# A change to a kernel

A Trainium2 kernel in Tile for eight cores. Each change is traced through the code before it is run; then its result is given, and at the end why.

## The inputs

From the reference program:

~~~python
kernel_name = 'mk_xattn_seq_d1_seqx_r4_71cd49'
_drawn_inputs = setup_float32
def setup_float32(seed: int=0):
    np.random.seed(seed)
    _w = jnp.asarray
    def _rec_inputs():
        import jax
        import jax.numpy as jnp
        _rk = jax.random.key(0)
        x = -0.000125 + 0.9999 * jax.random.normal(jax.random.fold_in(_rk, 1), (16, 112, 512), jnp.float32)
        _lenS = 112 - jax.random.randint(jax.random.fold_in(_rk, 7), (16,), 0, max(1, 112 // 4) + 1, jnp.int32)
        _lenS2 = 375 - jax.random.randint(jax.random.fold_in(_rk, 8), (16,), 0, max(1, 375 // 4) + 1, jnp.int32)
        _ctx_1024P = jax.random.normal(jax.random.fold_in(_rk, 11), (16, 16, 256), jnp.float32)
        _ctx_1024c = jax.random.dirichlet(jax.random.fold_in(_rk, 511), 0.3 * jnp.ones((16,), jnp.float32), (16, 375))
        _ctx_1024t = jnp.einsum('bsk,bkd->bsd', _ctx_1024c, _ctx_1024P)
        _ctx_1024t = _ctx_1024t * jax.lax.rsqrt(jnp.mean(jnp.square(_ctx_1024t)) + 1e-12) * 0.953939
        ctx_1024 = 4.13588e-05 + 0.999923 * (_ctx_1024t + 0.3 * jax.random.normal(jax.random.fold_in(_rk, 611), (16, 375, 256), jnp.float32))
        return (x, ctx_1024)
    x, ctx_1024 = _rec_inputs()
    def _L0_xattn_setup():
        import jax, jax.numpy as jnp
        import numpy as np
        EPS = 1e-06
        def _rmsnorm(x, w):
            var = jnp.mean(jnp.square(x), axis=-1, keepdims=True)
            return x * jax.lax.rsqrt(var + EPS) * w
        key = jax.random.key(0)
        ks = jax.random.split(key, 6)
        B, N, M = (4, 1024, 512)
        d_model, memory_dim = (512, 256)
        hidden_states = jax.random.normal(ks[0], (B, N, d_model), dtype=jnp.float32)
        memory = jax.random.normal(ks[1], (B, M, memory_dim), dtype=jnp.float32)
        W_mem = jax.random.normal(ks[2], (d_model, memory_dim), dtype=jnp.float32) / np.sqrt(memory_dim)
        W_gate = jax.random.normal(ks[3], (d_model, 2 * d_model), dtype=jnp.float32) / np.sqrt(2 * d_model)
        b_gate = jax.random.normal(ks[4], (d_model,), dtype=jnp.float32) * 0.01
        norm_w = jnp.ones((d_model,), dtype=jnp.float32)
        return {'hidden_states': hidden_states, 'memory': memory, 'W_mem': W_mem, 'W_gate': W_gate, 'b_gate': b_gate, 'norm_w': norm_w}
    _L0_xattn_all = _L0_xattn_setup()
    _L0_xattn_in = {k: v for k, v in _L0_xattn_all.items() if k in ('W_mem', 'W_gate', 'b_gate', 'norm_w')}
    del _L0_xattn_all
    return {'x': x, 'ctx_1024': ctx_1024, 'L0_xattn_W_mem': _L0_xattn_in['W_mem'], 'L0_xattn_W_gate': _L0_xattn_in['W_gate'], 'L0_xattn_b_gate': _L0_xattn_in['b_gate'], 'L0_xattn_norm_w': _L0_xattn_in['norm_w']}
def setup_float32(seed=0):
    import zlib
    import numpy as np
    out = dict(_drawn_inputs(seed))
    spreads = {'L0_xattn_norm_w': (1.0, 0.2)}
    factors = {'L0_xattn_b_gate': 50.776}
    for name, (base, spread) in spreads.items():
        noise = np.random.default_rng([zlib.crc32(name.encode()), seed]).standard_normal(out[name].shape)
        drawn = base * np.exp(spread * noise) if base else spread * noise
        out[name] = jnp.asarray(drawn.astype(out[name].dtype))
    for name, factor in factors.items():
        out[name] = (out[name] * factor).astype(out[name].dtype)
    return out
def setup_inputs():
    return {k: jnp.asarray(v).astype(jnp.bfloat16) for k, v in setup_float32(0).items()}
~~~

## The kernel

This version passes the check below.

~~~python
from concourse import mybir
from concourse.libnrt import (
    CoreAddress,
    get_dma_mask_from_physical,
    logical_to_physical_core_id,
)
AF = mybir.ActivationFunctionType
ALU = mybir.AluOpType
AX = mybir.AxisListType
BF = mybir.dt.bfloat16
F32 = mybir.dt.float32
I32 = mybir.dt.int32
SP = mybir.EngineType.SP
POOL = mybir.EngineType.Pool
PE = mybir.EngineType.PE
ACT = mybir.EngineType.Activation
DVE = mybir.EngineType.DVE
NB = 2
N = 112
D = 512
E = 256
M = 375
MP = 125
MT = 3
EPS = 1e-6
FS = D // 8
def input_shard_spec():
    axes = ("core_a", "core_b", "hbm")
    return {
        "x": (axes, None, None),
        "ctx_1024": (axes, None, None),
        "L0_xattn_W_gate": (axes, None),
    }
def kernel(tc, ins, outs):
    nc = tc.nc
    x, mem = ins["x"], ins["ctx_1024"]
    w, wg = ins["L0_xattn_W_mem"], ins["L0_xattn_W_gate"]
    bg, nw = ins["L0_xattn_b_gate"], ins["L0_xattn_norm_w"]
    out = outs[0]
    groups = [list(range(8))]
    with tc.sbuf_pool(name="sb", bufs=1) as sb, tc.psum_pool(name="ps", bufs=1) as ps:
        xn = [sb.tile([N, D], BF, name=f"xn{b}") for b in range(NB)]
        wn = [sb.tile([128, 2, E], BF, name=f"wn{i}") for i in range(2)]
        mn = [sb.tile([MP, MT, E], BF, name=f"mn{b}") for b in range(NB)]
        wgs = sb.tile([FS, 2 * D], BF, name="wgs")
        bgb = sb.tile([N, D], BF, name="bgb")
        nwb = sb.tile([N, D], BF, name="nwb")
        ident = sb.tile([128, 128], BF, name="ident")
        zer = sb.tile([128, D], BF, name="zer")
        epst = sb.tile([128, 1], F32, name="epst")
        mhalf = sb.tile([N, 1], F32, name="mhalf")
        junk = sb.tile([128, 1], F32, name="junk")
        nc.vector.memset(zer[:], 0.0)
        mv = mem.rearrange("b (p t) e -> p b t e", t=MT)
        wv = w.rearrange("(k p) e -> p k e", p=128)
        nc.sync.dma_start(out=xn[0][:], in_=x[0])
        nc.sync.dma_start(out=mn[0][:], in_=mv[:, 0])
        nc.sync.dma_start(out=wn[0][:], in_=wv[:, 0:2])
        nc.sync.dma_start(out=wn[1][:], in_=wv[:, 2:4])
        nc.sync.dma_start(out=wgs[:], in_=wg[:, :])
        nc.sync.dma_start(
            out=bgb[:], in_=bg.rearrange("(o f) -> o f", o=1).broadcast_to([N, D])
        )
        nc.sync.dma_start(out=xn[1][:], in_=x[1])
        nc.sync.dma_start(out=mn[1][:], in_=mv[:, 1])
        nc.sync.dma_start(
            out=nwb[:], in_=nw.rearrange("(o f) -> o f", o=1).broadcast_to([N, D])
        )
        nc.gpsimd.memset(ident[:], 1.0)
        nc.gpsimd.affine_select(
            out=ident[:], in_=ident[:], pattern=[[-1, 128]],
            compare_op=ALU.is_equal, fill=0.0, base=0, channel_multiplier=1,
        )
        nc.vector.memset(epst[:], EPS)
        nc.gpsimd.memset(mhalf[:], -0.5)
        recv = sb.tile([N, 7, NB, D], BF, name="recv")
        mine = [sb.tile([N, D], BF, name=f"mine{b}") for b in range(NB)]
        xT = [sb.tile([128, 4, N], BF, name=f"xT{b}") for b in range(NB)]
        qT = [sb.tile([128, 2, N], BF, name=f"qT{b}") for b in range(NB)]
        mT = [sb.tile([128, 2, M], BF, name=f"mT{b}") for b in range(NB)]
        wT = sb.tile([128, 2, D], BF, name="wT")
        w2T = sb.tile([128, 4, FS], BF, name="w2T")
        part1 = [sb.tile([128, 2, FS], BF, name=f"part1{i}") for i in range(2)]
        partg = sb.tile([128, 2, FS], BF, name="partg")
        full1 = [sb.tile([128, 8, 2, FS], BF, name=f"full1{i}") for i in range(2)]
        fullg = sb.tile([128, 8, 2, FS], BF, name="fullg")
        PT = [sb.tile([MP, MT, N], BF, name=f"PT{b}") for b in range(NB)]
        PTl = sb.tile([MP, N], BF, name="PTl")
        cT = [sb.tile([128, 2, N], BF, name=f"cT{b}") for b in range(NB)]
        def tp():
            return ps.tile([128, 1024], BF, name="tp", tag="tp", bufs=3)
        def mm(shape, name):
            return ps.tile(shape, F32, name=name, tag="mm", bufs=2)
        H = D // 2
        halves = (slice(0, H), slice(H, D))
        g0 = [ps.tile([N, D], F32, name=f"gt0{h}") for h in range(2)]
        g1 = ps.tile([N, D], F32, name="gt1")
        gt = (
            ((halves[0], g0[0][:, 0:H]), (halves[1], g0[1][:, 0:H])),
            ((halves[0], g1[:, 0:H]), (halves[1], g0[0][:, 0:H])),
        )
        def warm(b, n=D):
            nc.tensor.matmul(
                (g0[0], g1, g0[1])[b][:, 0:n], lhsT=zer[:, 0:N], rhs=zer[:, 0:n], start=True, stop=False,
                skip_group_check=True,
            )
        def x_tr(b):
            pt = tp()
            for k in range(4):
                nc.tensor.transpose(
                    pt[:, k * N : (k + 1) * N], xn[b][:, k * 128 : (k + 1) * 128],
                    ident[0:N, 0:N],
                )
            src = pt[:, 0 : 4 * N].rearrange("p (k n) -> p k n", k=4)
            if b == 0:
                for ks in (slice(0, 2), slice(2, 4)):
                    nc.vector.tensor_copy(out=xT[b][:, ks], in_=src[:, ks])
            else:
                nc.vector.tensor_copy(out=xT[b][:], in_=src)
        def q_mm(b):
            qp = (
                mm([128, 2, N], "qp") if b == 0
                else ps.tile([128, 2, N], F32, name="qq", tag="tp", bufs=3)
            )
            for i in range(2):
                for et in range(2):
                    for j in range(2):
                        k = 2 * i + j
                        nc.tensor.matmul(
                            qp[:, et, :], lhsT=wn[i][:, j, et * 128 : (et + 1) * 128],
                            rhs=xT[b][:, k], start=(k == 0 and et == 0),
                            stop=(k == 3 and et == 1), skip_group_check=True,
                        )
            if b == 0:
                nc.vector.tensor_scalar_mul(qT[b][:], qp[:], float(D) ** -0.5)
            else:
                nc.scalar.mul(qT[b][:], qp[:], float(D) ** -0.5)
        def m_tr(b):
            for ets in ((0,), (1,)) if b == 0 else ((0, 1),):
                pt = tp()
                for et in ets:
                    for t in range(MT):
                        nc.tensor.transpose(
                            pt[:, et * 384 + t * 128 : et * 384 + t * 128 + MP],
                            mn[b][:, t, et * 128 : (et + 1) * 128], ident[0:MP, 0:MP],
                        )
                lo, hi = ets[0], ets[-1] + 1
                dst = mT[b][:, lo:hi].rearrange("p e (t m) -> p e t m", t=MT)
                src = pt[:, 0:768].rearrange("p (e t m) -> p e t m", e=2, t=MT)
                yield lambda: nc.vector.tensor_copy(
                    out=dst, in_=src[:, lo:hi, :, 0:MP]
                )
        def w_tr(et):
            pt = tp()
            for k in range(4):
                nc.tensor.transpose(
                    pt[:, k * 128 : (k + 1) * 128],
                    wn[k // 2][:, k % 2, et * 128 : (et + 1) * 128], ident[:],
                )
            return lambda: nc.scalar.mul(wT[:, et, :], pt[:, 0:D], 0.5)
        def wg_tr():
            pt = tp()
            for c in range(8):
                nc.tensor.transpose(
                    pt[:, c * FS : (c + 1) * FS], wgs[:, c * 128 : (c + 1) * 128],
                    ident[0:FS, 0:FS],
                )
            src = pt[:, 0 : 8 * FS].rearrange("p (c f) -> p c f", c=8)
            for i in range(2):
                nc.scalar.copy(part1[i][:], src[:, 2 * i : 2 * i + 2])
            nc.scalar.copy(w2T[:], src[:, 4:8])
        def g_mm():
            gp = mm([128, 2, FS], "gp")
            for et in range(2):
                for k in range(4):
                    nc.tensor.matmul(
                        gp[:, et, :], lhsT=wn[k // 2][:, k % 2, et * 128 : (et + 1) * 128],
                        rhs=w2T[:, k, :], start=(k == 0), stop=(k == 3),
                    )
            nc.scalar.copy(partg[:], gp[:])
        sps, dgs, Ps = {}, {}, {}
        def s_mm(b):
            sps[b] = mm([N, M], "sp")
            for et in range(2):
                nc.tensor.matmul(
                    sps[b][:], lhsT=qT[b][:, et, :], rhs=mT[b][:, et, :],
                    start=(et == 0), stop=(et == 1),
                )
        nmx = [sb.tile([N, 1], F32, name=f"nmx{b}") for b in range(NB)]
        rs = [sb.tile([N, 1], F32, name=f"rs{b}") for b in range(NB)]
        ssum = [sb.tile([N, 1], F32, name=f"ssum{b}") for b in range(NB)]
        def smax(b):
            nc.vector.reduce_max(nmx[b][:], sps[b][:], axis=AX.X, negate=True)
        def sexp(b):
            Ps[b] = sb.tile([N, M], BF, name=f"P{b}")
            nc.scalar.activation(
                Ps[b][:], sps[b][:], AF.Exp, bias=nmx[b][:], scale=1.0,
                accum_out=ssum[b][:],
            )
        def sdiag(b):
            nc.vector.reciprocal(rs[b][:], ssum[b][:])
            dgs[b] = sb.tile([N, N], BF, name=f"dg{b}")
            nc.vector.tensor_scalar_mul(dgs[b][:], ident[0:N, 0:N], rs[b][:])
        def pt_of(b, t):
            return PTl[:] if (b, t) == (0, 2) else PT[b][:, t, :]
        def p_tr(b):
            pp = mm([MP, MT, N], "pp")
            last = ps.tile([MP, N], F32, name="pl", tag="tp", bufs=3) if b == 0 else None
            for t in range(MT):
                nc.tensor.matmul(
                    last[:] if (b, t) == (0, 2) else pp[:, t, :],
                    lhsT=Ps[b][:, t * MP : (t + 1) * MP], rhs=dgs[b][:],
                    start=True, stop=True,
                )
            if b == 0:
                nc.vector.tensor_copy(out=PT[b][:, 0:2], in_=pp[:, 0:2])
                nc.scalar.copy(PTl[:], last[:])
            else:
                nc.scalar.copy(PT[b][:], pp[:])
        def c_mm(b):
            for et in range(2):
                cp = (
                    mm([128, N], "cp") if et == 0
                    else ps.tile([128, N], F32, name="cq", tag="tp", bufs=3)
                )
                for t in range(MT):
                    nc.tensor.matmul(
                        cp[:], lhsT=mn[b][:, t, et * 128 : (et + 1) * 128],
                        rhs=pt_of(b, t), start=(t == 0), stop=(t == MT - 1),
                    )
                nc.scalar.copy(cT[b][:, et, :], cp[:])
        def bias(b, i=0):
            c, g = gt[b][i]
            if b != i:
                nc.vector.tensor_copy(out=g, in_=bgb[:, c])
            else:
                nc.scalar.copy(g, bgb[:, c])
        def gx_mm(b, ks=range(4), sel=(0, 1)):
            for k in ks:
                for c, g in (gt[b][i] for i in sel):
                    nc.tensor.matmul(
                        g, lhsT=xT[b][:, k, :],
                        rhs=full1[k // 2][:, c.start // FS : c.stop // FS, k % 2, :],
                        start=False, stop=False, skip_group_check=True,
                    )
        cxs = ([], [])
        def gate_mm(b, i):
            c, g = gt[b][i]
            for et in range(2):
                nc.tensor.matmul(
                    g, lhsT=cT[b][:, et, :],
                    rhs=fullg[:, c.start // FS : c.stop // FS, et, :],
                    start=False, stop=(et == 1), skip_group_check=True,
                )
        def cx_mm(b, i):
            cx = ps.tile([N, D], F32, name=f"cx{b}", tag="tp", bufs=3)[:, 0:H]
            cxs[b].append(cx)
            for et in range(2):
                nc.tensor.matmul(
                    cx, lhsT=cT[b][:, et, :], rhs=wT[:, et, halves[i]],
                    start=(et == 0), stop=(et == 1),
                )
        th = [sb.tile([N, D], BF, name=f"th{b}") for b in range(NB)]
        gc = [sb.tile([N, D], BF, name=f"gc{b}") for b in range(NB)]
        fu = [sb.tile([N, D], BF, name=f"fu{b}") for b in range(NB)]
        fw = [sb.tile([N, D], BF, name=f"fw{b}") for b in range(NB)]
        sq = [sb.tile([N, D], BF, name=f"sq{b}") for b in range(NB)]
        def tanh(b, i):
            nc.scalar.activation(th[b][:, halves[i]], gt[b][i][1], AF.Tanh, scale=0.5)
        def mix(b, i):
            h = halves[i]
            nc.vector.scalar_tensor_tensor(
                gc[b][:, h], th[b][:, h], 1.0, cxs[b][i], op0=ALU.add, op1=ALU.mult
            )
        def addx(b, i):
            h = halves[i]
            nc.vector.tensor_add(fu[b][:, h], gc[b][:, h], xn[b][:, h])
        ms = sb.tile([N, 1], F32, name="ms")
        rr0 = sb.tile([N, 1], F32, name="rr0")
        def norm_pool():
            nc.vector.tensor_tensor_reduce(
                sq[0][:], fu[0][:], fu[0][:], 1.0 / D, EPS, ALU.mult, ALU.add, ms[:],
            )
            nc.gpsimd.tensor_tensor(rr0[:], ms[:], mhalf[:], op=ALU.pow)
            nc.vector.tensor_mul(fw[0][:], fu[0][:], nwb[:])
        def last0():
            nc.vector.tensor_scalar_mul(mine[0][:], fw[0][:], rr0[:])
        def norm_act(b):
            ss = [sb.tile([N, 1], F32, name=f"ss{b}{i}") for i in range(2)]
            nc.scalar.activation(
                sq[b][:, halves[0]], fu[b][:, halves[0]], AF.Square,
                scale=float(D) ** -0.5, accum_out=ss[0][:],
            )
            nc.vector.tensor_tensor_reduce(
                sq[b][:, halves[1]], fu[b][:, halves[1]], fu[b][:, halves[1]],
                1.0 / D, EPS, ALU.mult, ALU.add, ss[1][:],
            )
            nc.vector.tensor_mul(fw[b][:], fu[b][:], nwb[:])
            rr = sb.tile([N, 1], F32, name=f"rr{b}")
            nc.scalar.activation(
                rr[:], ss[1][:], AF.Abs_reciprocal_sqrt, scale=1.0, bias=ss[0][:]
            )
            nc.vector.tensor_scalar_mul(mine[b][:], fw[b][:], rr[:])
        with tc.manual_schedule(engines={PE, ACT, DVE}):
            nc.scalar.activation(junk[:], epst[:], AF.Exp)
            for i in range(4):
                warm(i % 3)
            x_tr(0)
            warm(0, 256)
            for ev in m_tr(0):
                ev()
            q_mm(0)
            bias(0, 0)
            bias(0, 1)
            wg_tr()
            s_mm(0)
            smax(0)
            w_tr(0)()
            x_tr(1)
            (ev_m1,) = m_tr(1)
            sexp(0)
            ev_m1()
            g_mm()
            pieces = ((full1[0], part1[0]), (full1[1], part1[1]), (fullg, partg))
            with tc.collective(
                replica_groups=groups, shared_outs=[p[0][:] for p in pieces], sems=3
            ) as cg:
                for i, (dst, src) in enumerate(pieces):
                    cg.remote_dma_broadcast_einops(
                        dst[:].rearrange("p r c f -> p r (c f)"),
                        src[:].rearrange("p c f -> p (c f)"),
                        remote_sem=cg.sems[i], repeat="R p f -> S p R f",
                    )
                for i, (dst, src) in enumerate(pieces):
                    cg.wait_inc(cg.sems[i], 16, acquire=[dst[:]])
            q_mm(1)
            gx_mm(0, (0,))
            sdiag(0)
            ev_w1 = w_tr(1)
            p_tr(0)
            ev_w1()
            s_mm(1)
            smax(1)
            gx_mm(0, (1,))
            c_mm(0)
            bias(1, 0)
            sexp(1)
            gx_mm(0, (2, 3))
            gate_mm(0, 0)
            cx_mm(0, 0)
            gate_mm(0, 1)
            cx_mm(0, 1)
            tanh(0, 0)
            tanh(0, 1)
            sdiag(1)
            bias(1, 1)
            p_tr(1)
            gx_mm(1, sel=(0,))
            gx_mm(1, (0,), sel=(1,))
            c_mm(1)
            gx_mm(1, (1, 2, 3), sel=(1,))
            for i in range(2):
                gate_mm(1, i)
                cx_mm(1, i)
            for i in range(2):
                mix(0, i)
            for i in range(2):
                addx(0, i)
            for i in range(2):
                tanh(1, i)
            nc.scalar.activation(junk[:], epst[:], AF.Abs_reciprocal_sqrt)
            norm_pool()
            last0()
            for i in range(2):
                mix(1, i)
            for i in range(2):
                addx(1, i)
            norm_act(1)
        parts = (
            (range(1, 2), range(2, 5, 2), range(5, 7), range(3, 4), range(7, 8)),
            (range(1, 2), range(2, 5, 2), range(5, 7), range(3, 4), range(7, 8)),
        )
        base = (0, len(parts[0]))
        with tc.collective(
            replica_groups=groups, shared_outs=[recv[:]], sems=sum(map(len, parts))
        ) as cc:
            ov = out.rearrange("(r b) n d -> n r b d", b=NB)
            for arm in tc.SwitchCoreId([POOL, SP], n=128):
                rank = arm.logical % 8
                root = arm.logical - rank
                rp = logical_to_physical_core_id(root)
                addr = CoreAddress.from_physical(rp)
                def mask_of(r):
                    return get_dma_mask_from_physical(
                        logical_to_physical_core_id(root + r), rp
                    )
                if rank == 0:
                    cc.wait_entry_barrier(synchronizes=[recv[:]])
                    nc.sync.dma_start(out=ov[:, 0, 0], in_=mine[0][:])
                    for b in range(NB):
                        for g, part in enumerate(parts[b]):
                            rows = slice(part.start, part.stop, part.step)
                            slots = slice(part.start - 1, part.stop - 1, part.step)
                            if b == 0 and 7 in part:
                                nc.sync.dma_start(out=ov[:, 0, 1], in_=mine[1][:])
                            inc = sum(mask_of(r).bit_count() for r in part)
                            cc.wait_inc(
                                cc.sems[base[b] + g], inc,
                                acquire=[recv[:, slots, b, :]],
                            )
                            nc.sync.dma_start(
                                out=ov[:, rows, b], in_=recv[:, slots, b, :]
                            )
                else:
                    for b in range(NB):
                        g = [rank in part for part in parts[b]].index(True)
                        cc.remote_dma(
                            recv[:, rank - 1, b, :], mine[b][:],
                            remote_sem=cc.sems[base[b] + g],
                            pid=addr.pnc, routing_id=addr.rid,
                            dma_engine_mask=mask_of(rank),
                        )
~~~

## The check

Each version is built for the chip and then run in the instruction-level simulator with its race detector on. The run must end, and the outputs must be finite and agree with the reference within bounds. A version can fail by a data race, a semaphore race, a deadlock, NaN or inf, wrong values, a read of memory that it has not written, or a refusal by the build. The simulator fills memory that was never written with NaN and refuses most reads of bytes that still belong to an earlier tile. Tile gives a tile its slot at its first write; tiles of one tag take their slots in the order in which the code first writes them, while other ready work may be reordered; a deadlock over slots is found when the kernel is built. The race detector takes semaphore waits and drains, with what follows from them, as order. Queue order serves between TensorE's matmuls and transposes, except in the row-tile case below; on another engine it does not order a compute instruction's write after an earlier compute instruction's read, whatever the distance. It also counts as data races, when nothing orders them, two engines on one PSUM bank and 32-partition quadrant, reads included; two matmuls from different row tiles of one tiling mode into one bank and quadrant; and two Pool instructions in which different Q7 cores both read or both write the same 16 partitions, the cores being counted from each operand's start partition. A wait on an engine's compute instruction covers its earlier compute instructions. Most reads of SBUF or PSUM bytes last written under another tensor's name are refused, padding included.

## Change 1, to the kernel above

~~~diff
--- before.py
+++ after.py
@@ -1,3 +1,4 @@
+import struct
 from concourse import mybir
 from concourse.libnrt import (
     CoreAddress,
@@ -24,6 +25,10 @@
 MT = 3
 EPS = 1e-6
 FS = D // 8
+XC = 4
+def bf16_floor(v):
+    bits = struct.unpack("<I", struct.pack("<f", v))[0] & 0xFFFF0000
+    return struct.unpack("<f", struct.pack("<I", bits))[0]
 def input_shard_spec():
     axes = ("core_a", "core_b", "hbm")
     return {
@@ -262,7 +267,13 @@
                 )
         th = [sb.tile([N, D], BF, name=f"th{b}") for b in range(NB)]
         gc = [sb.tile([N, D], BF, name=f"gc{b}") for b in range(NB)]
-        fu = [sb.tile([N, D], BF, name=f"fu{b}") for b in range(NB)]
+        fx = [sb.tile([N, XC + D], BF, name=f"fu{b}") for b in range(NB)]
+        fu = [t[:, XC:] for t in fx]
+        rest = EPS * D
+        for i in range(XC):
+            col = bf16_floor(rest**0.5)
+            nc.gpsimd.memset(fx[0][:, i : i + 1], col)
+            rest = max(rest - col * col, 0.0)
         fw = [sb.tile([N, D], BF, name=f"fw{b}") for b in range(NB)]
         sq = [sb.tile([N, D], BF, name=f"sq{b}") for b in range(NB)]
         def tanh(b, i):
@@ -276,13 +287,21 @@
             h = halves[i]
             nc.vector.tensor_add(fu[b][:, h], gc[b][:, h], xn[b][:, h])
         ms = sb.tile([N, 1], F32, name="ms")
+        junkw = sb.tile([N, XC + H], BF, name="junkw")
         rr0 = sb.tile([N, 1], F32, name="rr0")
+        ss00 = sb.tile([N, 1], F32, name="ss00")
+        def square0():
+            nc.scalar.activation(
+                junkw[:], fx[0][:, 0 : XC + H], AF.Square,
+                scale=float(D) ** -0.5, accum_out=ss00[:],
+            )
         def norm_pool():
             nc.vector.tensor_tensor_reduce(
-                sq[0][:], fu[0][:], fu[0][:], 1.0 / D, EPS, ALU.mult, ALU.add, ms[:],
+                sq[0][:, halves[1]], fu[0][:, halves[1]], fu[0][:, halves[1]],
+                1.0 / D, ss00[:], ALU.mult, ALU.add, ms[:],
             )
             nc.gpsimd.tensor_tensor(rr0[:], ms[:], mhalf[:], op=ALU.pow)
-            nc.vector.tensor_mul(fw[0][:], fu[0][:], nwb[:])
+            nc.vector.tensor_mul(fw[0][:], fu[0], nwb[:])
         def last0():
             nc.vector.tensor_scalar_mul(mine[0][:], fw[0][:], rr0[:])
         def norm_act(b):
@@ -295,7 +314,7 @@
                 sq[b][:, halves[1]], fu[b][:, halves[1]], fu[b][:, halves[1]],
                 1.0 / D, EPS, ALU.mult, ALU.add, ss[1][:],
             )
-            nc.vector.tensor_mul(fw[b][:], fu[b][:], nwb[:])
+            nc.vector.tensor_mul(fw[b][:], fu[b], nwb[:])
             rr = sb.tile([N, 1], F32, name=f"rr{b}")
             nc.scalar.activation(
                 rr[:], ss[1][:], AF.Abs_reciprocal_sqrt, scale=1.0, bias=ss[0][:]
@@ -355,6 +374,7 @@
             sdiag(1)
             bias(1, 1)
             p_tr(1)
+            square0()
             gx_mm(1, sel=(0,))
             gx_mm(1, (0,), sel=(1,))
             c_mm(1)
@@ -364,7 +384,6 @@
                 cx_mm(1, i)
             for i in range(2):
                 mix(0, i)
-            for i in range(2):
                 addx(0, i)
             for i in range(2):
                 tanh(1, i)
~~~

### Trace

1. The diff, hunk by hunk.
 - `import struct`: host code only.
 - `XC = 4` and `bf16_floor`: host constants, no memory.
 - `fu` becomes `fx[b]`, shape [112, 516] BF, tile name still `fu{b}`; `fu[b]` is now the view `t[:, XC:]`, 512 columns. Four Pool memsets write `fx[0][:, i : i + 1]`.
 - New tiles `junkw` [112, 260] BF and `ss00` [112, 1] F32. `square0` reads `fx[0][:, 0 : XC + H]`, writes `junkw` and accumulates into `ss00`. `norm_pool` reduces only half 1, with `ss00[:]` where `EPS` was; `fu[0][:]` becomes `fu[0]`.
 - `norm_act`: `fu[b][:]` becomes `fu[b]`.
 - The schedule gains `square0()` after `p_tr(1)`.
 - `mix(0, i)` and `addx(0, i)` merge into one loop.
 - No PSUM tag, collective semaphore or receive slot is altered.

2. The constants. `rest = EPS * D` is 1e-6 * 512 = 5.12e-4. Trip 0: the root is about 0.02263, truncated to a bf16 not above it, and `rest` drops to a small remainder. Trips 1 and 2 each root and truncate that remainder. Trip 3 leaves less still, and `max(..., 0.0)` keeps the argument of the root non-negative. Could a column be NaN? No. A zero remainder gives `bf16_floor(0.0)`, which is 0.0. The squares sum to just under 5.12e-4, and with scale D^-0.5 the accumulated contribution is about 1e-6, the old EPS. The arithmetic idea is sound.

3. The memsets. Each writes one 2-byte column of `fx[0]` at partitions 0..111 from Pool. The columns are disjoint (bytes 0-1, 2-3, 4-5, 6-7), and each starts at a multiple of 2, which the Trainium skill requires for bf16. All four start at partition 0, so the same Q7 core serves the same 16 partitions each time. No Pool race arises. Together they write columns 0..3, and only on `fx[0]`.

4. The view. `fu[b] = t[:, XC:]` starts 8 bytes into the row. `fu[b][:, h]` with `h = slice(0, 256)` covers columns 4..259 of `fx[b]`; with `slice(256, 512)` it covers 260..515. Is there an out-of-bounds access? 4 + 512 = 516, the tile's width, so no. The operand `fu[0]` passed without `[:]` is already an access pattern of [112, 512], matching `fw[0][:]` and `nwb[:]`.

5. Padding of the other batch. Does anything read `fx[1][:, 0:4]`, which no line writes? `norm_act(1)` reads `fu[1][:, halves[0]]`, `fu[1][:, halves[1]]` and `fu[1]`, all from column 4 on. It closes: the four padding columns of batch 1 are never read.

6. Space. Each `fx` row grows by 8 bytes, `junkw` adds 520 bytes and `ss00` 4 bytes, before padding. The growth is small.

7. `square0` itself. Shapes: `junkw` is [112, 260] and the input is 4 + 256 = 260 columns, so they agree. ScalarE reads and writes SBUF, with a bf16 output and an F32 accumulator. `AF.Square` with an immediate scale and `accum_out` is the form already used in `norm_act`. The operands are legal by their forms.

8. Who writes the 260 input columns before `square0` reads them? Columns 0..3 come from the memsets. Columns 4..259 are `fu[0][:, halves[0]]`. Their only writer is `addx(0, 0)`: `nc.vector.tensor_add(fu[b][:, h], gc[b][:, h], xn[b][:, h])`. No memset or DMA touches these bytes.

9. Where does that writer stand in the schedule? The order inside `with tc.manual_schedule(engines={PE, ACT, DVE})` is:
 - `tanh(0, 0)`, `tanh(0, 1)`, `sdiag(1)`, `bias(1, 1)`, `p_tr(1)`;
 - `square0()`;
 - `gx_mm(1, sel=(0,))`, `gx_mm(1, (0,), sel=(1,))`, `c_mm(1)`, the rest of `gx_mm(1)`;
 - `gate_mm(1, i)` and `cx_mm(1, i)` for i = 0, 1;
 - only then the loop `mix(0, i)`, `addx(0, i)`.
 Thus `square0` is issued before the first write of columns 4..259. On the printed lines `gc[0]`, from which `addx(0, 0)` computes, is not written either, since `mix(0, 0)` also stands below.

10. Could dependency tracking put `addx(0, 0)` in front of `square0`? Dependencies follow the order in which instructions are traced. For `fx[0]` the traced order is four memsets, then the ACT read, then the DVE write. The edges are memset before `square0` (columns 0..3) and `square0` before `addx(0, 0)` (a write after a read, columns 4..259). No edge runs from `addx(0, 0)` to `square0`. ACT and DVE are also among the manual engines. The semaphore for the second edge makes DVE wait for ACT, so it enforces the wrong order.

11. Is this a race, then? The read and the write of columns 4..259 are on different engines but are ordered by that dependency. There is no unordered pair, so the race detector has nothing here. There is no cycle either: `square0` needs only the memsets, and `addx(0, 0)` needs `square0`, `mix(0, 0)` and `xn[0]`.

12. Do the bytes hold something harmless? The pool has `bufs=1`, and `fu0` is a tile under its own name with its own slot, written nowhere earlier. The slot is given at the memset of column 0, and columns 4..259 are then untouched storage. The simulator fills such bytes with NaN. `square0` therefore reads 256 never-written columns in each of 112 partitions. If the run went on, `ss00` would be NaN, `norm_pool` would carry it into `ms`, `rr0` would follow, and `mine[0]` would be NaN on every core.

13. `norm_pool`. The position that held the float `EPS` takes `ss00[:]`, an F32 [112, 1] operand starting at partition 0 like the other inputs. The Trainium skill allows a [P, 1] scalar operand on VectorE; the printed lines do not show how the builder treats this argument. `ss00` is written by `square0` earlier in the trace, so its order is tracked. Half 1 is written by `addx(0, 1)` before this line, so that read closes.

14. The merged loop. Trip 0 is `mix(0, 0)`, `addx(0, 0)`; trip 1 is `mix(0, 1)`, `addx(0, 1)`. Each `addx` reads the half of `gc[0]` just written, a tracked dependency. `cxs[0]` still has both entries from `cx_mm(0, 0)` and `cx_mm(0, 1)`, and the release order of the `tp` slots is not harmed. The removed line carried only a second loop header.

15. Weighing. One fault is certain on every schedule: `square0` reads columns 4..259 of `fx[0]` before their only writer, `addx(0, 0)`, and the dependency tracking preserves that order. It is met at the ACT read itself, before any NaN could reach an output, so a read of never-written memory is the first failure; a report in terms of NaN is the next most likely wording. The `ss00[:]` operand is a lesser doubt. The forecast is that the check fails with a read of memory that was never written.

Verdict before the run: it reads memory that it has not written, or goes out of bounds (chance of passing: 3 in 100).

### Result

The version read memory that it had not written, or went out of bounds.

~~~text
concourse.bass_interp.WorkerFailure: Worker process crashed during simulation: 2 (exit code 1), 3 (exit code 1), 4 (exit code 1), 5 (exit code 1), 6 (exit code 1), 7 (exit code 1)
Worker 2 raised RuntimeError: Attempt to read data for sbuf tensor fu0_163 (id: 52) accessed memory that's partially uninitialized
(The other workers' errors are in this exception's `raised`, and on stderr.)
~~~

## Trying a fix

Steps 8, 9 and 12 found this fault. Worker 2's `fu0_163` is the tile named `fu0`, `fx[0]`; "partially uninitialized" fits columns 0..3 written and 4..259 not. The read must follow `addx(0, 0)`; after the merged loop it still precedes `norm_pool`, which needs `ss00`.

~~~diff
--- before.py
+++ after.py
@@ -375,5 +375,4 @@
             bias(1, 1)
             p_tr(1)
-            square0()
             gx_mm(1, sel=(0,))
             gx_mm(1, (0,), sel=(1,))
@@ -386,4 +385,5 @@
                 mix(0, i)
                 addx(0, i)
+            square0()
             for i in range(2):
                 tanh(1, i)
~~~

All 260 input columns are now written before the ACT read, and `ss00` is written before `norm_pool`. ACT waits for `addx(0, 0)`, which needs only work issued earlier, so no cycle appears; tiles and slots stay as they were. The failing version reached simulation, so the build accepted `ss00[:]` as the scalar. Its value as the starting term of the reduction was hidden by the first fault and is the main remaining risk. Chance of passing: 91 in 100.

The patched version passed the check.

The run confirms that tracing `square0()` below `addx(0, 0)` cures the fault; it was not run on a chip. The move asks for no wait beyond what the read needs, though `tanh(1, i)` now stands behind the square, and so behind its wait for `addx(0, 0)`, in the ACT queue. Given up is the early ACT place: the square now stands behind the copies of `c_mm(1)`. The code shows another place, directly after `addx(0, 0)` inside the loop. The pass shows `ss00[:]` and the four padding columns only within the output bounds.

## Why change 1 failed

The deciding rule, that reading never-written bytes is refused, is the checker's; the order comes from the code, since Tile takes dependencies from the traced order. Before the change no ACT instruction read `fu[0]`, and `norm_pool`, its first reader, stood below both `addx(0, i)`. A chip would be harmed (not run): `ss00` would be summed from stale SBUF bytes and would spoil `rr0` and `mine[0]`.

The trace in hindsight. The forecast was right. Steps 8 and 9 decided it, and step 10 rules out a rescue by dependency tracking. The lesser doubt of step 13, whether the builder takes `ss00[:]` in the position of `EPS`, was already settled by the failing run, which got past the build into simulation. Its value there, and the four-column padding sum of step 2, are kept unchanged in the patched version; that pass shows only that the outputs stay within bounds.

To carry over. When a new read of a tile is inserted, in a hand-ordered schedule or elsewhere, find the writer of every column it reads and check that each writer is traced earlier; initialising a few padding columns does not cover the rest of the tile.
